# A change to a kernel

A Trainium2 kernel in raw Bass. Each change is traced through the code before it is run; then its result is given, and at the end why.

## The inputs

From the reference program:

~~~python
kernel_name = 'mk_decoder_postln_d2_seqx_r8_7c4b15'
~~~

The reference program's inputs, by name, type and shape:

~~~text
x: float32 [4, 256, 128]
ctx_1024: float32 [4, 256, 128]
L0_attn_W: float32 [128, 128]
L0_attn_ln_gamma: float32 [128]
L0_attn_ln_beta: float32 [128]
L0_attn_eta: float32 []
L0_attn_lam_logit: float32 []
L0_xattn_igate_kernel: float32 [384, 4]
L0_xattn_igate_bias: float32 [4]
L0_xattn_fgate_kernel: float32 [384, 4]
L0_xattn_fgate_bias: float32 [4]
L0_xattn_outnorm_scale: float32 [128]
L0_ffn_router_w: float32 [128, 14]
L0_ffn_w1: float32 [14, 128, 256]
L0_ffn_b1: float32 [14, 256]
L0_ffn_w2: float32 [14, 256, 128]
L0_ffn_b2: float32 [14, 128]
L1_attn_Wq: float32 [128, 128]
L1_attn_Wk: float32 [128, 128]
L1_attn_Wv: float32 [128, 128]
L1_attn_Wo: float32 [128, 128]
L1_attn_norm_w: float32 [16]
L1_xattn_Wq: float32 [128, 128]
L1_xattn_bq: float32 [128]
L1_xattn_Wk: float32 [128, 128]
L1_xattn_bk: float32 [128]
L1_xattn_Wv: float32 [128, 128]
L1_xattn_bv: float32 [128]
L1_xattn_Wo: float32 [128, 128]
L1_xattn_bo: float32 [128]
L1_ffn_w1_w: float32 [512, 128]
L1_ffn_w1_s: float32 [512]
L1_ffn_w2_w: float32 [512, 128]
L1_ffn_w2_s: float32 [512]
L1_ffn_h1_w: float32 [512, 512]
L1_ffn_h1_s: float32 [512]
L1_ffn_h2_w: float32 [512, 512]
L1_ffn_h2_s: float32 [512]
L1_ffn_w3_w: float32 [128, 512]
L1_ffn_w3_s: float32 [128]
~~~

## The kernel

This version passes the check below. Parts that the changes do not touch are left out, as marked.

~~~python
from contextlib import ExitStack
import numpy as np
import concourse.bass as bass
import concourse.mybir as mybir
F32 = mybir.dt.float32
BF16 = mybir.dt.bfloat16
I32 = mybir.dt.int32
U32 = mybir.dt.uint32
ALU = mybir.AluOpType
ACT = mybir.ActivationFunctionType
AX = mybir.AxisListType
P = 128
D = 128
NB = 4
S = 256
T = NB * S
NT = T // P
HALVES = S // P
DH = 8
C = 16
NJ = S // C
XH, XD = 4, 32
E, FF = 14, 256
NSEG = (T + E * (P - 1)) // P
LH, LD = 8, 16
AH, AD = 16, 8
HID = 512
LN_EPS = 1e-5
MASKED = -float(2 ** 15)
CONST = {}
# ... lines 31 to 57 left out
NCONST = max(b for _, b in CONST.values())
def decoder(nc, x, ctx, xT_d, ctxT_d, consts, cbf, w, out, upto=99):
    es = ExitStack()
    with es:
        def sb(name, shape, dt=F32):
            return es.enter_context(nc.sbuf_tensor(name, shape, dt))
        def sem(name):
            return es.enter_context(nc.semaphore(name))
        cst = sb("cst", [P, NCONST])
        def K(name):
            a, b = CONST[name]
            return cst[:, a:b]
# ... lines 70 to 81 left out
        ps = es.enter_context(nc.psum_tensor("ps", [P, 8, 512], F32))
# ... lines 83 to 129 left out
        xs_scr = nc.dram_tensor("xs_scr", [NSEG * P, D], F32, kind="Internal").ap()
        ys_scr = nc.dram_tensor("ys_scr", [NSEG * P, D], F32, kind="Internal").ap()
        u_scr = nc.dram_tensor("u_scr", [NB, S, D], F32, kind="Internal").ap()
        k_scr = nc.dram_tensor("k_scr", [NB, 3, AD, AH * S], BF16, kind="Internal").ap()
        block = es.enter_context(nc.Block())
        NPR = NB * NJ * (C - 1)
# ... lines 136 to 139 left out
        X = work[:, 4 * T:6 * T].rearrange("p (v t) -> p v t", v=2)
# ... lines 141 to 169 left out
        J_DVE = 8
# ... lines 171 to 179 left out
        N_LAGS = C - 1
# ... lines 181 to 238 left out
        def done(ins, wait=True):
            steps["n"] += 1
            ins.then_inc(v, 1)
            if wait:
                nc.vector.wait_ge(v, steps["n"])
        def rsqrt(src, n, first=0):
            e = nc.vector
            y, h, u = (a[:, first:first + n] for a in (rs_y, rs_h, rs_t))
            done(e.tensor_scalar(u.bitcast(I32), src.bitcast(I32), 1, None, ALU.logical_shift_right))
            done(e.tensor_scalar(y.bitcast(I32), u.bitcast(I32), -1.0, 1597463007.0, ALU.mult, ALU.add))
            done(e.scalar_tensor_tensor(h, src, -0.5, y, ALU.mult, ALU.mult))
            for i in range(3):
                done(e.tensor_tensor(u, h, y, ALU.mult))
                if i < 2:
                    done(e.scalar_tensor_tensor(h, u, 1.5, h, ALU.add, ALU.mult), wait=False)
                done(e.scalar_tensor_tensor(y, u, 1.5, y, ALU.add, ALU.mult))
        def norm_stats(src, stats_taken, first, last):
            e = nc.vector
            if not stats_taken:
                for n in range(first, last):
                    done(e.bn_stats(stats[:, n, :], src[:, n, :]), wait=(n == last - 1))
            for n in range(first, last):
                done(e.bn_aggr(mv[:, n, :], stats[:, n, :]), wait=(n == last - 1))
            done(e.tensor_scalar(rs_v[:, first:last], mv[:, first:last, 1], LN_EPS, None, ALU.add))
            rsqrt(rs_v[:, first:last], last - first, first)
        def layer_norm(src, dst, last_sem=None, stats_taken=False, first=0, last=NT):
            norm_stats(src, stats_taken, first, last)
            for n in range(first, last):
                i = nc.vector.tensor_scalar(dst[:, n, :], src[:, n, :], mv[:, n, 0:1], rs_y[:, n:n + 1],
                                            ALU.subtract, ALU.mult)
                if last_sem is None:
                    done(i, wait=(n == last - 1))
                else:
                    i.then_inc(last_sem, 1)
        def add_half(h, bank, other):
            e = nc.vector
            q = slice(4 * h, 4 * h + 4)
            done(e.tensor_tensor(zN[:, q, :], ps[:, bank, :].rearrange("p (n d) -> p n d", d=D), other[:, q, :], ALU.add))
            for n in range(4 * h, 4 * h + 4):
                done(e.bn_stats(stats[:, n, :], zN[:, n, :]), wait=(n == NT - 1))
        turns = {"pe": 0, "act": 0}
        def pe_turn(src, ready, base, banks=(6, 7), halves=(0, 1)):
            if 0 in halves:
                if turns["pe"]:
                    nc.tensor.wait_ge(xt_sb, 2 * turns["pe"])
                turns["pe"] += 1
            for h in halves:
                for n in range(4 * h, 4 * h + 4):
                    nc.tensor.wait_ge(ready, base + n + 1)
                    nc.tensor.transpose(ps[:, banks[h], (n % 4) * P:(n % 4 + 1) * P], src[:, n, :],
                                        K("ident")).then_inc(xt_ps, 1)
        def act_turn(dst, banks=(6, 7), halves=(0, 1)):
            turns["act"] += 0 in halves
            k = turns["act"] - 1
            for h in halves:
                nc.scalar.wait_ge(xt_ps, NT * k + 4 * (h + 1))
                nc.scalar.copy(dst[:, h * 512:(h + 1) * 512], ps[:, banks[h], :]).then_inc(xt_sb, 1)
        X_ps = [ps[:, 2 * a:2 * a + 2, :].rearrange("p b c -> p (b c)") for a in (0, 3)]
        def chunks(a, j0, j1):
            return a.rearrange("p (b j t) -> p b j t", b=NB, t=C)[:, :, j0:j1, :]
# ... lines 299 to 383 left out
            def k3(a, b):
                return kT[:, :].rearrange("p (c t) -> p c t", t=C)[:, :, a:b]
            def products(lag):
                if lag > 2:
                    e.wait_ge(n_ps, 2 * (lag - 2))
                e.tensor_tensor(prod[:, lag % 2, 0:2 * n_of[lag - 1]].rearrange("p (c t) -> p c t", c=NB * NJ),
                                k3(lag, C), k3(0, C - lag), ALU.mult).then_inc(pr_ok, 1)
# ... lines 391 to 501 left out
        N_IN = 6
        def inner_norm(e, first, last, step):
            e.wait_ge(ld_g0, 32)
            for n in range(first, last):
                step(e.tensor_scalar(aN[:, n, :], zN[:, n, :], mv[:, n, 0:1], rs_y[:, n:n + 1], ALU.subtract, ALU.mult),
                     n == last - 1)
            q = slice(first, last)
            step(e.tensor_tensor(aN[:, q, :], aN[:, q, :], g0[:, 0:1, :].broadcast_to([P, last - first, D]), ALU.mult))
            step(e.tensor_tensor(zN[:, q, :], aN[:, q, :], bN[:, q, :], ALU.add))
        def pool_inner_norm(e):
            e.wait_ge(in_stats, 1)
            count = [0]
            def step(i, wait=True):
                count[0] += 1
                i.then_inc(in_pool, 1)
                if wait:
                    e.wait_ge(in_pool, count[0])
            inner_norm(e, N_IN, NT, step)
        phases = {"sync": [], "pool": [pool_delta, pool_inner_norm], "act": [act_delta], "dve": [dve_delta, dve_delta_out], "pe": [pe_delta]}
        LATE = {}
        def turn(n_before):
            def pe(e):
                pe_turn(xN, ln_out, NT * n_before)
            def act(e):
                act_turn(xT)
            phases["pe"].append(pe)
            phases["act"].append(act)
# ... lines 529 to 545 left out
        CT = work[:, 6 * T + 768:6 * T + 768 + 4 * 384].rearrange("p (s c) -> p s c", s=4)
# ... lines 547 to 574 left out
        NXH = NB * XH
        def pool_mlstm(e):
            e.wait_ge(fs_ok, 1)
            e.wait_ge(fs_late, 1)
            e.memset(Va[:, :, :, XD:], 1.0).then_inc(va_ok, 1)
            e.memset(m3[:, :], 0.0).then_inc(va_ok, 1)
            e.wait_ge(ld_ctx, 48)
            e.tensor_copy(Va[:, :, :, 0:XD], ctxN[:, :, :].rearrange("p n (h k) -> p n h k", k=XD)).then_inc(va_ok, 1)
        def dve_mlstm_gates(e):
            e.wait_ge(ld_w1, 80)
            e.tensor_tensor(wgc[:, :], wg[:, 1, :], wg[:, 2, :], ALU.add).then_inc(gate_w, 1)
            e.wait_ge(gate_c, 1)
            done(e.tensor_tensor(gc[:, :, :], ps[:, 5, 0:64].rearrange("p (n g) -> p n g", n=NT),
                                 wgb[:, :].unsqueeze(1).broadcast_to([P, NT, 2 * XH]), ALU.add))
        def dve_mlstm(e):
            def one_head(h):
                e.tensor_scalar(Qz[:, h, :], xT[:, :], K("hm4")[:, h:h + 1], None, ALU.mult).then_inc(qz_ok, 1)
# ... lines 592 to 625 left out
            def weigh(k):
                e.wait_ge(s_ps, k + 1)
                e.wait_ge(d_sb, k + 1)
                if k >= 4 and k % 2 == 0:
                    e.wait_ge(pv_ps, k // 2 - 1)
                e.scalar_tensor_tensor(CT[:, k % 4, :], ps[:, 2 + k % 2, 0:384], float(XD) ** -0.5, Dm[:, k % 2, :],
                                       ALU.mult, ALU.mult).then_inc(ct_sb, 1)
            def normalise(b):
                e.wait_ge(t_ps, b + 1)
                tt = ps[:, 5, :].rearrange("p (f h k) -> p f h k", f=HALVES, h=XH)
                done(e.tensor_copy(nrm_s[:, :, 0:XH], tt[:, :, :, XD]))
                done(e.scalar_tensor_tensor(nrm_a[:, :, 0:XH], nrm_s[:, :, 0:XH], -1.0, nrm_s[:, :, 0:XH], ALU.mult, ALU.max))
                done(e.tensor_tensor(nrm_a[:, :, 0:XH], nrm_a[:, :, 0:XH], enm[:, :, XH * b:XH * b + XH], ALU.max))
                done(e.tensor_scalar(nrm_a[:, :, 0:XH], nrm_a[:, :, 0:XH], 1e-6, None, ALU.add))
                done(e.reciprocal(nrm_s[:, :, 0:XH], nrm_a[:, :, 0:XH]))
                e.tensor_tensor(aN[:, 2 * b:2 * b + 2, :].rearrange("p f (h k) -> p f h k", k=XD), tt[:, :, :, 0:XD],
                                nrm_s[:, :, 0:XH].unsqueeze(3).broadcast_to([P, HALVES, XH, XD]), ALU.mult).then_inc(h_sb, 1)
            g32 = aN[:, :, :].rearrange("p n (h k) -> p (n h) k", k=XD)
            b32 = bN[:, :, :].rearrange("p n (h k) -> p (n h) k", k=XD)
            G = NT * XH
# ... lines 646 to 682 left out
            def decays(k):
                b, h = divmod(k, XH)
                e.wait_ge(e_ps, k + 1)
                if k >= 2:
                    e.wait_ge(ct_sb, k - 1)
                e.activation(Dm[:, k % 2, 0:S], ps[:, k % 2, 0:S], ACT.Exp, bias=gg[:, 0, k:k + 1])
                e.activation(Dm[:, k % 2, S:], ps[:, k % 2, S:384], ACT.Exp, bias=gg[:, 1, k:k + 1]).then_inc(d_sb, 1)
            def take_out(b):
                e.wait_ge(pv_ps, XH // 2 * (b + 1))
                if b:
                    e.wait_ge(t_ps, b)
                e.copy(Oxs[:, :], ps[:, 4, :]).then_inc(o_sb, 1)
# ... lines 695 to 699 left out
        def pe_mlstm_gates(e):
            e.wait_ge(gate_w, 1)
            e.wait_ge(ld_ctx, 48)
            for n in range(NT):
                m = e.matmul(ps[:, 5, 8 * n:8 * n + 8], ctxT[:, n * P:(n + 1) * P], wgc[:, :], start=True, stop=True)
            m.then_inc(gate_c, 1)
        LATE.update(dve_gates=dve_mlstm_gates, pe_gates=pe_mlstm_gates)
        def pe_mlstm(e):
# ... lines 708 to 724 left out
            def logits(k):
# ... lines 726 to 728 left out
                E_ = ps[:, k % 2, :]
# ... lines 730 to 739 left out
            def mix(u):
                b, g = divmod(u, XH // 2)
                if g == 0 and b:
                    e.wait_ge(o_sb, b)
                e.wait_ge(ct_sb, 2 * (u + 1))
                for i in range(2):
                    e.matmul(ps[64 * i:64 * i + 64, 4, g * S:(g + 1) * S], Va[:, 2 * b, 2 * g + i, :],
                             CT[:, (2 * u + i) % 4, 0:S], start=True, stop=True)
                for i in range(2):
                    m = e.matmul(ps[64 * i:64 * i + 64, 4, g * S + P:(g + 1) * S], Va[:, 2 * b + 1, 2 * g + i, :],
                                 CT[:, (2 * u + i) % 4, S:384], start=False, stop=True, skip_group_check=True)
                m.then_inc(pv_ps, 1)
            def to_tokens(b):
                e.wait_ge(o_sb, b + 1)
                if b:
                    e.wait_ge(h_sb, b)
                else:
                    e.wait_ge(em_in, 1)
                for f in range(HALVES):
                    for g in range(2):
                        i = 2 * f + g
                        m = e.transpose(ps[:, 5, i * P:(i + 1) * P], Oxs[:, g * S + f * P:g * S + (f + 1) * P], K("ident"))
                m.then_inc(t_ps, 1)
# ... lines 763 to 827 left out
        def pool_moe(e):
            e.wait_ge(pos_ok, 1)
            e.wait_ge(ld_moe, 16 * 6)
            for n in range(NT):
                e.indirect_dma_start(xs_scr, bass.IndirectOffsetOnAxis(ap=pos[:, n:n + 1].bitcast(U32), axis=0),
                                     xN[:, n, :], None).then_inc(sorted_out, 16)
            LATE["pool_keys"](e)
            e.wait_ge(ys_out, 48)
            for n in range(NT):
                e.indirect_dma_start(aN[:, n, :], None, ys_scr,
                                     bass.IndirectOffsetOnAxis(ap=pos[:, n:n + 1].bitcast(U32), axis=0)).then_inc(y_in[n], 16)
# ... lines 839 to 853 left out
            def turn_in(s):
                if s % G3 == 0:
                    e.wait_ge(xs_in[s // G3], 16)
                if s >= 2:
                    e.wait_ge(xt2_sb, s - 1)
                e.transpose(ps[:, s % 2, 0:P], xs[:, s, :], K("ident")).then_inc(xt2_ps, 1)
            def layer1(s):
                e.wait_ge(xt2_sb, s + 1)
                e.wait_ge(w1_ok, s + 1)
                if s >= 2:
                    e.wait_ge(hT_ok, s - 1)
                for f in range(2):
                    m = e.matmul(ps[:, 2 + s % 2, f * P:(f + 1) * P], w1c[:, s % 4, f * P:(f + 1) * P], xsT[:, s, :],
                                 start=True, stop=True)
                m.then_inc(h_ps, 1)
            def layer2(s):
                e.wait_ge(hT_ok, s + 1)
                if s >= 2:
                    e.wait_ge(ys_ok, s - 1)
                k = e.value_load(eid[0:1, s:s + 1], min_val=0, max_val=E - 1)
                for f in range(2):
                    m = e.matmul(ps[:, 6 + s % 2, 0:D], hT[:, s % 4, f * P:(f + 1) * P],
                                 w2[:, f, bass.ds(k, 1), :].rearrange("p o d -> p (o d)"), start=(f == 0), stop=(f == 1))
                m.then_inc(y_ps, 1)
# ... lines 878 to 884 left out
        def act_moe(e):
            e.wait_ge(dl_ok, 1)
            e.activation(bN[:, 0, 0:NT * E].rearrange("p (n e) -> p n e", e=E), dl[:, :, :], ACT.Exp).then_inc(ex_ok, 1)
            LATE["act_keys"](e)
            for s in range(NSEG):
                e.wait_ge(h_ps, s + 1)
                if s >= 4:
                    e.wait_ge(y_ps, s - 3)
                for f in range(2):
                    i = e.activation(hT[:, s % 4, f * P:(f + 1) * P], ps[:, 2 + s % 2, f * P:(f + 1) * P], ACT.Gelu,
                                     bias=w1c[:, s % 4, FF + f:FF + f + 1])
                i.then_inc(hT_ok, 1)
# ... lines 897 to 934 left out
            def take_weights(s):
                if s >= 4:
                    e.wait_ge(hT_ok, s - 3)
                experts[s] = e.value_load(eid[0:1, s:s + 1], min_val=0, max_val=E - 1)
                e.tensor_copy(w1c[:, s % 4, :], w1[:, bass.ds(experts[s], 1), :].rearrange("p o f -> p (o f)")).then_inc(w1_ok, 1)
# ... lines 940 to 969 left out
        CL = work[:, 3 * T:6 * T].rearrange("p (s c) -> p s c", s=8)
# ... lines 971 to 986 left out
        NLH = NB * LH
        def pool_linear(e):
            e.wait_ge(pv_ps, NXH // 2)
            e.memset(Vl[:, :, :, LD:], 1.0).then_inc(vl_one, 1)
# ... lines 991 to 993 left out
            e.wait_ge(ld_l1, 16 * 12)
            e.wait_ge(ys_ok, NSEG)
            def project(b, bank):
                for i in range(2):
                    e.matmul(ps[:, bank + i, :], l1w[:, i, :], xT[:, b * 512:(b + 1) * 512], start=True, stop=True).then_inc(lq_ps, 1)
            project(0, 0)
            for n in range(NT):
                if n == NT // 2:
                    pe_turn(xN, ln_out, NT * 2, halves=(1,))
                    e.wait_ge(xt_sb, 6)
                m = e.matmul(ps[:, 4 + n // 4, (n % 4) * P:(n % 4 + 1) * P], xT[:, n * P:(n + 1) * P], l1w[:, 2, :],
                             start=True, stop=True)
            m.then_inc(lv_ps, 1)
            def scores(k):
                b, h = divmod(k, LH)
                if k >= 4:
                    e.wait_ge(lc_sb, k - 3)
                if k % (2 * LH) == 0:
                    e.wait_ge(lk_sb, k // (2 * LH) + 1)
                e.wait_ge(lz_ok, k + 1)
                c0 = b * S
                e.matmul(ps[:, k % 4, 0:S], KTs[:, c0:c0 + P], Qz[:, h, c0:c0 + S], start=True, stop=True)
                e.matmul(ps[:, k % 4, S:384], KTs[:, c0 + P:c0 + S], Qz[:, h, c0 + P:c0 + S],
                         start=True, stop=True).then_inc(ls_ps, 1)
            def mix(u):
                b, g = divmod(u, LH // 4)
                if g == 0 and b >= 2:
                    e.wait_ge(lo_sb, b - 1)
                e.wait_ge(lc_sb, 4 * (u + 1))
                if u == 0:
                    e.wait_ge(lv_sb, 1)
                for i in range(4):
                    e.matmul(ps[32 * i:32 * i + 32, 4 + b % 2, g * S:(g + 1) * S], Vl[:, 2 * b, 4 * g + i, :],
                             CL[:, (4 * u + i) % 8, 0:S], start=True, stop=True)
                for i in range(4):
                    m = e.matmul(ps[32 * i:32 * i + 32, 4 + b % 2, g * S + P:(g + 1) * S], Vl[:, 2 * b + 1, 4 * g + i, :],
                                 CL[:, (4 * u + i) % 8, S:384], start=False, stop=True, skip_group_check=True)
                m.then_inc(lo_ps, 1)
            def to_tokens(b):
                e.wait_ge(lo_sb, b + 1)
                e.wait_ge(lk_sb, 2)
                if b >= 2:
                    e.wait_ge(lh_sb, b - 1)
                for i in range(4):
                    f, g = divmod(i, 2)
                    m = e.transpose(ps[:, 6 + b % 2, i * P:(i + 1) * P], Osb[:, (b % 2) * 512 + g * S + f * P:(b % 2) * 512 + g * S + (f + 1) * P],
                                    K("ident"))
                m.then_inc(lt_ps, 1)
            for k in range(NLH):
                scores(k)
                if k == 3:
                    project(1, 6)
                if k % 4 == 1 and k > 4:
                    mix((k - 5) // 4)
                if k % LH == 4 and k > LH:
                    to_tokens(k // LH - 1)
            mix(NLH // 4 - 1)
            to_tokens(NB - 1)
        def pe_linear_out(e):
            e.wait_ge(lw_ok, 1)
            for n in range(NT):
                if n % 4 == 0:
                    e.wait_ge(xt_sb, 7 + n // 4)
                m = e.matmul(ps[:, 4 + n // 4, (n % 4) * P:(n % 4 + 1) * P], oT[:, n * P:(n + 1) * P], l1w[:, 3, :],
                             start=True, stop=True)
                if n % 4 == 3:
                    m.then_inc(ly_ps, 1)
        def act_linear(e):
            act_turn(xT, halves=(0,))
            e.wait_ge(lq_ps, 1)
            e.copy(Qs[:, 0:512], ps[:, 0, :]).then_inc(lq_sb, 1)
            e.wait_ge(lq_ps, 2)
            e.copy(KTs[:, 0:512], ps[:, 1, :]).then_inc(lk_sb, 1)
            act_turn(xT, halves=(1,))
            e.wait_ge(lv_ps, 1)
            e.wait_ge(vl_one, 1)
            e.copy(Vl[:, :, :, 0:LD], ps[:, 4:6, :].rearrange("p b (n h k) -> p (b n) h k", h=LH, k=LD)).then_inc(lv_sb, 1)
            e.wait_ge(lq_ps, 3)
            e.copy(Qs[:, 512:], ps[:, 6, :]).then_inc(lq_sb, 1)
            e.wait_ge(lq_ps, 4)
            e.copy(KTs[:, 512:], ps[:, 7, :]).then_inc(lk_sb, 1)
            e.wait_ge(kp_out, 16 * NB)
            for b in range(NB):
                e.wait_ge(lo_ps, LH // 4 * (b + 1))
                if b >= 2:
                    e.wait_ge(lt_ps, b - 1)
                e.copy(Osb[:, (b % 2) * 512:(b % 2) * 512 + 512], ps[:, 4 + b % 2, :]).then_inc(lo_sb, 1)
        def dve_linear(e):
            e.wait_ge(ld_l1, 16 * 12)
            e.tensor_scalar(l1w[:, 3, :], l1w[:, 3, :], nrm[:, :], None, ALU.mult).then_inc(lw_ok, 1)
            def one_head(k):
                b, h = divmod(k, LH)
                if h == 0:
                    e.wait_ge(lq_sb, b // 2 + 1)
                e.tensor_scalar(Qz[:, h, b * S:(b + 1) * S], Qs[:, b * S:(b + 1) * S], K("hm8")[:, h:h + 1], None,
                                ALU.mult).then_inc(lz_ok, 1)
            for k in range(LH):
                one_head(k)
            def normalise(b):
                e.wait_ge(lt_ps, b + 1)
                tt = ps[:, 6 + b % 2, :].rearrange("p (f h k) -> p f h k", f=HALVES, h=LH)
                su, ab = nrm_s[:, :, 0:LH], nrm_a[:, :, 0:LH]
                done(e.tensor_copy(su, tt[:, :, :, LD]))
                done(e.scalar_tensor_tensor(ab, su, -1.0, su, ALU.mult, ALU.max))
                done(e.tensor_scalar(ab, ab, 1.0, None, ALU.max))
                done(e.reciprocal(su, ab))
                e.tensor_tensor(aN[:, 2 * b:2 * b + 2, :].rearrange("p f (h k) -> p f h k", k=LD), tt[:, :, :, 0:LD],
                                su.unsqueeze(3).broadcast_to([P, HALVES, LH, LD]), ALU.mult).then_inc(lh_sb, 1)
            g16 = aN[:, :, :].rearrange("p n (h k) -> p (n h) k", k=LD)
            b16 = bN[:, :, :].rearrange("p n (h k) -> p (n h) k", k=LD)
            G = NT * LH
            def head_norm(b):
                q = slice(b * G // NB, (b + 1) * G // NB)
                e.wait_ge(lh_sb, b + 1)
                done(e.tensor_tensor(b16[:, q, :], g16[:, q, :], g16[:, q, :], ALU.mult))
                done(e.tensor_reduce(hs1[:, q], b16[:, q, :], AX.X, ALU.add))
            for k in range(NLH):
                e.wait_ge(ls_ps, k + 1)
                if k >= 8 and k % 4 == 0:
                    e.wait_ge(lo_ps, k // 4 - 1)
                e.tensor_tensor(CL[:, k % 8, :], ps[:, k % 4, 0:384], K("causal"), ALU.mult).then_inc(lc_sb, 1)
                if k + LH < NLH:
                    one_head(k + LH)
                if k % LH == 6 and k > LH:
                    normalise(k // LH - 1)
                if k % LH == 0 and k >= 2 * LH:
                    head_norm(k // LH - 2)
            head_norm(NB - 2)
            normalise(NB - 1)
            head_norm(NB - 1)
            done(e.tensor_scalar(rs_v[:, 0:G], hs1[:, 0:G], 1.0 / LD, LN_EPS, ALU.mult, ALU.add))
            rsqrt(rs_v[:, 0:G], G)
            for h in range(2):
                q = slice(h * G // 2, (h + 1) * G // 2)
                e.tensor_tensor(g16[:, q, :], g16[:, q, :], rs_y[:, q].unsqueeze(2).broadcast_to([P, G // 2, LD]),
                                ALU.mult).then_inc(lm_ok, NT // 2)
            for h in range(2):
                e.wait_ge(ly_ps, h + 1)
                add_half(h, 4 + h, xN)
            layer_norm(zN, xN, ln_out, stats_taken=True)
        def turn_heads(ready):
            phases["pe"].append(lambda e: pe_turn(aN, ready, 0))
            phases["act"].append(lambda e: act_turn(oT))
        if upto >= 3:
            phases["pool"].append(pool_linear)
            phases["act"].append(act_linear)
            phases["dve"].append(dve_linear)
            phases["pe"].append(pe_linear)
            turn_heads(lm_ok)
            phases["pe"] += [pe_linear_out, lambda e: LATE["values"](e)]
            turn(3)
        NR = 96
        ONES = float(np.array(0x3F803F80, np.uint32).view(np.float32))
        qf = work[:, 0:T]
        qr = work[:, T:2 * T]
        qp_early = work[:, 2 * T:3 * T + T // 2].bitcast(BF16).rearrange("p (c t) -> p c t", c=3)
        qp_last = arena[:, 14 * T:14 * T + 3 * S // 2].bitcast(BF16).rearrange("p (c t) -> p c t", c=3)
        def qp(c, b):
            return qp_early[:, c, b * S:(b + 1) * S] if b < NSLOT else qp_last[:, c, :]
        kf = work[:, 6 * T:7 * T]
        kr = work[:, 7 * T:8 * T]
        kp = work[:, 8 * T:9 * T + T // 2].bitcast(BF16).rearrange("p (c t) -> p c t", c=3)
        Qs_raw = [arena[:, 4 * T:6 * T], arena[:, 6 * T:8 * T], work[:, 6 * T:8 * T]]
        Ks_raw = [arena[:, 8 * T:10 * T], work[:, 9 * T:11 * T], work[:, 4 * T:6 * T]]
        NSLOT = 3
        Qt, Kt = ([a.bitcast(BF16).rearrange("p (h t) -> p h t", h=AH) for a in raw] for raw in (Qs_raw, Ks_raw))
        Vx = arena[:, 0:4 * T].rearrange("p (n h k) -> p n h k", n=NT, h=AH)
        Pb = work[:, 0:4 * T].rearrange("p (s c) -> p s c", s=8)
        Ox = work[:, 8 * T:9 * T]
        mS = sb("mS", [P, 2, 32])
        mt = sb("mt", [32, 2, P])
        mb = sb("mb", [32, 2, 3, P], BF16)
        xb = sb("xb", [P, NT, D])
        bq8 = sb("bq8", [P, 1])
        aq_ps = sem("aq_ps")
        av_ps = sem("av_ps")
        bq_ok = sem("bq_ok")
        aq_sb = sem("aq_sb")
        slot_clear = sem("slot_clear")
        av_sb = sem("av_sb")
        vx_one = sem("vx_one")
        qp_ok = [sem("qp_ok_first"), sem("qp_ok_rest")]
        pq_step = sem("pool_q_step")
        kp_ok = sem("kp_ok")
        kf_ps = sem("kf_ps")
        kstep = sem("k_split_step")
        slot_ld = [sem(f"slot_ld{i}") for i in range(NSLOT)]
        as_ps = sem("as_ps")
        as_used = sem("as_used")
        am_ps = sem("am_ps")
        am_parts = sem("am_parts")
        am_row = [sem("am_row0"), sem("am_row1")]
        at_ps = sem("at_ps")
        ap_sb = sem("ap_sb")
        ao_ps = sem("ao_ps")
        ao_sb = sem("ao_sb")
        ac_ps = sem("ac_ps")
        ah_sb = sem("ah_sb")
        ay_ps = sem("ay_ps")
        NSJ = 2 * AH // 2
        AHEAD = 3 * AH // 2
        SBANK = (0, 1, 7)
        HBANK = (7, 0)
        WIDE = NB * AH - AHEAD + 4
        def lbank(t):
            return 2 + t % 2 if t < WIDE else (2, 3, 0, 1)[t % 4]
        def pe_keys(e):
            e.wait_ge(ld_l1, 16 * 12)
            for b in range(2):
                m = e.matmul(ps[:, 6 + b, :], axw[:, 1, :], ctxT[:, b * 512:(b + 1) * 512], start=True, stop=True)
            m.then_inc(kf_ps, 1)
        def act_keys(e):
            e.wait_ge(kf_ps, 1)
            e.activation(kf, ps[:, 6:8, :].rearrange("p b c -> p (b c)"), ACT.Identity, bias=abq[:, 1:2]).then_inc(kf_ok, 1)
        def pool_keys(e):
            e.wait_ge(kf_ok, 1)
            n = 0
            for i in range(3):
                j = e.tensor_copy(kp[:, i, :], kf if i == 0 else kr)
                if i == 2:
                    j.then_inc(kp_ok, 1)
                    break
                j.then_inc(kstep, 1)
                e.wait_ge(kstep, n + 1)
                e.tensor_tensor(kr, kf if i == 0 else kr, kp[:, i, :], ALU.subtract).then_inc(kstep, 1)
                e.wait_ge(kstep, n + 2)
                n += 2
            e.wait_ge(kp_out, 16 * NB)
            e.memset(Qs_raw[2], 0.0).then_inc(slot_clear, 1)
            e.memset(Ks_raw[1], ONES).then_inc(slot_clear, 1)
        def sync_keys(e):
            e.wait_ge(kp_ok, 1)
            for b in range(NB):
                e.dma_start(k_scr[b].rearrange("c d (h t) -> (d h) c t", t=S),
                            kp[:, :, b * S:(b + 1) * S]).then_inc(kp_out, 16)
        def pool_softmax(e):
            e.wait_ge(lo_ps, NLH // 4)
            e.memset(Ks_raw[0], ONES).then_inc(slot_clear, 1)
            e.memset(Qs_raw[0], 0.0).then_inc(slot_clear, 1)
            e.memset(Vx[:, :, :, AD:], 1.0).then_inc(vx_one, 1)
            e.memset(Qs_raw[1], 0.0).then_inc(slot_clear, 1)
            e.memset(Ks_raw[2], ONES).then_inc(slot_clear, 1)
        def pe_values(e):
            for n in range(NT):
                m = e.matmul(ps[:, 2 + n // 4, (n % 4) * P:(n % 4 + 1) * P], ctxT[:, n * P:(n + 1) * P], axw[:, 2, :],
                             start=True, stop=True)
            m.then_inc(av_ps, 1)
        def pe_softmax(e):
            for b in range(2):
                e.wait_ge(xt_sb, 9 + b)
                e.matmul(ps[:, b, :], axw[:, 0, :], xT[:, b * 512:(b + 1) * 512], start=True, stop=True).then_inc(aq_ps, 1)
            e.wait_ge(av_sb, 1)
            e.wait_ge(aq_sb, 2)
            def score(s):
                b, r = divmod(s, NSJ)
                f, hp = divmod(r, AH // 2)
                if s >= 3:
                    e.wait_ge(as_used, s - 2)
                for h in range(2):
                    m = e.matmul(ps[:, SBANK[s % 3], h * S:(h + 1) * S], Qt[b % NSLOT][0:NR, 2 * hp + h, f * P:(f + 1) * P],
                                 Kt[b % NSLOT][0:NR, 2 * hp + h, :], start=True, stop=True)
                m.then_inc(as_ps, 1)
            def turn_max(b):
                e.wait_ge(as_used, NSJ * (b + 1))
                if b >= 2:
                    e.wait_ge(ah_sb, 2 * (b - 2) + 1)
                e.transpose(ps[0:32, 6, 0:P], mS[:, b % 2, :], K("ident")).then_inc(am_ps, 1)
            def logits(t):
                b, h = divmod(t, AH)
                if t < WIDE + 2:
                    if t >= 2:
                        e.wait_ge(ap_sb, t - 1)
                elif t < WIDE + 4:
                    e.wait_ge(as_used, NB * NSJ)
                else:
                    e.wait_ge(ap_sb, t - 3)
                if h == 0:
                    e.wait_ge(am_row[b % 2], 48 * (b // 2 + 1))
                for f in range(HALVES):
                    m = e.matmul(ps[:, lbank(t), f * S:(f + 1) * S], Kt[b % NSLOT][:, h, f * P:(f + 1) * P], Qt[b % NSLOT][:, h, :],
                                 start=True, stop=True)
                m.then_inc(at_ps, 1)
            def mix(u, f):
                b, g = divmod(u, AH // 4)
                if f == 0:
                    e.wait_ge(ap_sb, 4 * (u + 1))
                    if g == 0 and b:
                        e.wait_ge(ao_sb, b)
                for i in range(4):
                    m = e.matmul(ps[32 * i:32 * i + 32, 4 + g // 2, (g % 2) * S:(g % 2 + 1) * S], Vx[:, 2 * b + f, 4 * g + i, :],
                                 Pb[:, (4 * u + i) % 8, f * S:(f + 1) * S], start=(f == 0), stop=(f == 1))
                if f == 1:
                    m.then_inc(ao_ps, 1)
            def to_tokens(b, f):
                e.wait_ge(ao_sb, b + 1)
                if b or f:
                    e.wait_ge(ah_sb, 2 * b + f)
                e.wait_ge(am_parts, 3 * min(b + 2 + f, NB))
                for g in range(4):
                    m = e.transpose(ps[:, 6, g * P:(g + 1) * P], Ox[:, g * S + f * P:g * S + (f + 1) * P], K("ident"))
                m.then_inc(ac_ps, 1)
            for t in range(-AHEAD, NB * AH):
                s = t + AHEAD
                if s < NB * NSJ:
                    if s % NSJ == 0:
                        b = s // NSJ
                        e.wait_ge(slot_ld[b % NSLOT], 16 * 9 * (b // NSLOT + 1))
                    score(s)
                if s % NSJ == 1 and 0 < s // NSJ <= NB:
                    turn_max(s // NSJ - 1)
                if t >= 0:
                    logits(t)
                    if t % 4 in (1, 2) and t > 4:
                        mix((t - 5) // 4, t % 4 - 1)
                    if t % AH in (6, 10) and t > AH:
                        to_tokens(t // AH - 1, (t % AH - 6) // 4)
            mix(NB * AH // 4 - 1, 0)
            mix(NB * AH // 4 - 1, 1)
            pe_turn(aN, ah_sb, 0, HBANK, (0,))
            to_tokens(NB - 1, 0)
            to_tokens(NB - 1, 1)
            project_out(e, 0)
            pe_turn(aN, ah_sb, 0, HBANK, (1,))
            project_out(e, 1)
        def project_out(e, h):
            e.wait_ge(xt_sb, 11 + h)
            for n in range(4 * h, 4 * h + 4):
                m = e.matmul(ps[:, 2 + n // 4, (n % 4) * P:(n % 4 + 1) * P], oT[:, n * P:(n + 1) * P], axw[:, 3, :],
                             start=True, stop=True)
            m.then_inc(ay_ps, 1)
        def act_softmax(e):
            e.wait_ge(bq_ok, 1)
            for i in range(2):
                e.wait_ge(aq_ps, i + 1)
                e.activation(qf[:, i * 512:(i + 1) * 512], ps[:, i, :], ACT.Identity, bias=bq8[:, :],
                             scale=float(AD) ** -0.5).then_inc(aq_sb, 1)
            for t in range(NB * AH):
                e.wait_ge(at_ps, t + 1)
                if t >= 8 and t % 4 == 0:
                    e.wait_ge(ao_ps, t // 4 - 1)
                if t == 0:
                    e.wait_ge(pq_step, 2 * (NB - 2) + 1)
                if t == 2:
                    e.wait_ge(qp_ok[1], 3 * (NB - 1))
                e.activation(Pb[:, t % 8, :], ps[:, lbank(t), :], ACT.Exp).then_inc(ap_sb, 1)
                if t % AH == 2 and t > AH:
                    take(e, t // AH - 1)
            take(e, NB - 1)
        def take(e, b):
            e.wait_ge(ao_ps, AH // 4 * (b + 1))
            if b:
                e.wait_ge(ac_ps, 2 * b)
            e.copy(Ox[:, :], ps[:, 4:6, :].rearrange("p b c -> p (b c)")).then_inc(ao_sb, 1)
        def split_queries(e, b, parts, wait_rest):
            t = slice(b * S, (b + 1) * S)
            e.wait_ge(aq_sb, b // 2 + 1)
            for c in range(3):
                src = (qf if c == 0 else qr)[:, t]
                e.tensor_copy(qp(c, b), src).then_inc(parts, 1)
                if c < 2:
                    e.wait_ge(parts, parts_so_far(b) + c + 1)
                    wait_rest(e.tensor_tensor(qr[:, t], src, qp(c, b), ALU.subtract), c)
        def parts_so_far(b):
            return 3 * max(b - 1, 0)
        def pool_queries(e):
            e.wait_ge(ld_l1, 16 * 12)
            for b in range(1, NB):
                def wait_rest(i, c):
                    i.then_inc(pq_step, 1)
                    e.wait_ge(pq_step, 2 * (b - 1) + c + 1)
                split_queries(e, b, qp_ok[1], wait_rest)
            e.tensor_tensor(xb[:, :, :], xN[:, :, :], abr[:, 1:2, :].broadcast_to([P, NT, D]), ALU.add).then_inc(pq_step, 1)
        def dve_softmax(e):
            e.wait_ge(ld_l1, 16 * 12)
            e.tensor_scalar(bq8[:, :], abq[:, 0:1], float(AD) ** -0.5, None, ALU.mult).then_inc(bq_ok, 1)
            split_queries(e, 0, qp_ok[0], lambda i, c: done(i))
            e.wait_ge(vx_one, 1)
            e.wait_ge(av_ps, 1)
            for f in range(2):
                i = e.tensor_tensor(Vx[:, 4 * f:4 * f + 4, :, 0:AD],
                                    ps[:, 2 + f, :].rearrange("p (n h k) -> p n h k", h=AH, k=AD),
                                    abr[:, 0, :].rearrange("p (h k) -> p h k", k=AD).unsqueeze(1).broadcast_to([P, 4, AH, AD]),
                                    ALU.add)
            i.then_inc(av_sb, 1)
            def maxima(s):
                b, r = divmod(s, NSJ)
                f, hp = divmod(r, AH // 2)
                e.wait_ge(as_ps, s + 1)
                if r == 0 and b >= 2:
                    e.wait_ge(am_ps, b - 1)
                e.tensor_reduce(mS[:, b % 2, 4 * hp + f:4 * hp + f + 3:2], ps[:, SBANK[s % 3], :].rearrange("p (h k) -> p h k", h=2),
                                AX.X, ALU.max, negate=True).then_inc(as_used, 1)
            def parts_of_max(b):
                e.wait_ge(am_ps, b + 1)
                if b >= 2:
                    e.wait_ge(am_row[b % 2], 48 * (b // 2))
                o = mb[:, b % 2]
                done(e.tensor_copy(mt[:, 0, :], ps[0:32, 6, 0:P]))
                for i in range(3):
                    e.tensor_copy(o[:, i, :], mt[:, min(i, 1), :]).then_inc(am_parts, 1)
                    if i < 2:
                        e.wait_ge(am_parts, 3 * b + i + 1)
                        done(e.tensor_tensor(mt[:, 1, :], mt[:, i, :], o[:, i, :], ALU.subtract))
            def normalise(b, f):
                e.wait_ge(ac_ps, 2 * b + f + 1)
                tt = ps[:, 6, :].rearrange("p (h k) -> p h k", h=AH)
                done(e.reciprocal(nrm_s[:, f, :], tt[:, :, AD]))
                e.tensor_tensor(aN[:, 2 * b + f, :].rearrange("p (h k) -> p h k", k=AD), tt[:, :, 0:AD],
                                nrm_s[:, f, :].unsqueeze(2).broadcast_to([P, AH, AD]), ALU.mult).then_inc(ah_sb, 1)
            for b in range(NB):
                for r in range(NSJ):
# ... lines 1405 to 1417 left out
        PAIRS_Q = ((0, 3), (1, 2), (2, 1))
        PAIRS_K = ((0, 3), (0, 2), (0, 1))
        def sync_softmax(e):
            def load_keys(b):
                row = 0
                for c, n in PAIRS_K:
                    e.dma_start(Kt[b % NSLOT][row:row + n * AD, :, :].rearrange("p h t -> p (h t)"),
                                k_scr[b, c:c + n].rearrange("c d n -> (c d) n")).then_inc(slot_ld[b % NSLOT], 16)
                    row += n * AD
            def load_queries(b):
                row = 0
                for c, n in PAIRS_Q:
                    e.wait_ge(qp_ok[min(b, 1)], parts_so_far(b) + c + 1)
                    for _ in range(n):
                        e.dma_start(Qt[b % NSLOT][row:row + AD, :, :], qp(c, b)).then_inc(slot_ld[b % NSLOT], 16)
                        row += AD
# ... lines 1434 to 1440 left out
            def load_max(b):
                for i in range(3):
                    e.wait_ge(am_parts, 3 * b + i + 1)
                    e.dma_start(Qt[b % NSLOT][NR + i:NR + i + 1, :, :].rearrange("o h (f t) -> o (h f) t", f=2),
                                mb[:, b % 2, i, :]).then_inc(am_row[b % 2], 16)
            load_max(0)
            load_max(1)
            for b in range(NSLOT, NB):
                e.wait_ge(at_ps, AH * (b - NSLOT + 1))
                load_keys(b)
                load_queries(b)
# ... lines 1452 to 1520 left out
        def dve_ffn(e):
            e.wait_ge(ld_ffn, 16 * 7)
            e.tensor_tensor(fw3[:, :, :], fw3[:, :, :], fs3[:, :].unsqueeze(1).broadcast_to([P, 4, D]), ALU.mult).then_inc(fw3_ok, 1)
            for j in range(8):
                e.wait_ge(u_ps, j + 1)
                e.wait_ge(sg_ok, j + 1)
                e.scalar_tensor_tensor(fa[:, j // 4, j % 4, :], ps[:, 2 * (j % 4) + 1, :], fsc[:, 1, j % 4:j % 4 + 1],
                                       sg[:, j % 4, :], ALU.mult, ALU.mult).then_inc(h1_ok, 1)
            for h in range(2):
                e.wait_ge(fy_ps, h + 1)
                add_half(h, h, xN)
            layer_norm(zN, xN, ln_out, stats_taken=True)
# ... lines 1533 to 1536 left out
        def sync_tail(e):
            for h in range(2):
                e.wait_ge(ln_out, NT * (N_NORMS - 1) + 4 * (h + 1))
                e.dma_start(out.rearrange("(n p) d -> p n d", p=P)[:, 4 * h:4 * h + 4, :], xN[:, 4 * h:4 * h + 4, :]).then_inc(fin, 16)
            e.wait_ge(fin, 32)
            for q, n in final_loads:
                e.wait_ge(q, n)
        final_loads = [(ld_ctx, 48), (ld_w1, 80), (ld_moe, 16 * 6), (ld_l1, 16 * 12), (ld_ffn, 16 * 7)]
        N_NORMS = min(upto, 5) + 1
        @block.sync
        def _(e):
            sync_program(e)
        @block.gpsimd
        def _(e):
            for f in phases["pool"]:
                f(e)
        @block.scalar
        def _(e):
            for f in phases["act"]:
                f(e)
        @block.vector
        def _(e):
            for f in phases["dve"]:
                f(e)
        @block.tensor
        def _(e):
            for f in phases["pe"]:
                f(e)
LAST = 99
def _arrays(inputs):
    def by_width(a):
        return np.swapaxes(a.reshape(a.shape[:-1] + (AH, AD)), -1, -2).reshape(a.shape)
    g = {k: np.asarray(a) for k, a in inputs.items()}
    p = np.arange(P)
# ... lines 1571 to 1578 left out
    return {
# ... lines 1580 to 1590 left out
        "loT": c(g["L1_attn_Wo"].T), "norm_w": c(np.tile(g["L1_attn_norm_w"], LH)[:, None]),
# ... lines 1592 to 1598 left out
def _program(nc, arrays, mybir_, upto=99):
    a = {n: nc.dram_tensor("in_" + n, v.shape, mybir_.dt.from_np(v.dtype), kind="ExternalInput").ap()
         for n, v in arrays.items()}
    out = nc.dram_tensor("out_y", (T, D), F32, kind="ExternalOutput").ap()
    fixed = ("x", "ctx", "xT", "ctxT", "consts", "cbf")
    decoder(nc, a["x"], a["ctx"], a["xT"], a["ctxT"], a["consts"], a["cbf"],
            {n: v for n, v in a.items() if n not in fixed}, out, upto)
def kernel(**inputs):
    import concourse.bacc as _bacc
    from concourse import mybir as _mybir
    from concourse.bass_utils import run_bass_kernel_spmd as _run
    arrays = _arrays(inputs)
    nc = _bacc.Bacc("TRN2", target_bir_lowering=False, num_devices=1)
    _program(nc, arrays, _mybir)
    r = _run(nc, [{"in_" + n: v for n, v in arrays.items()}], core_ids=[0])
    return np.asarray(r.results[0]["out_y"]).reshape(NB, S, D)
~~~

## The check

Each version is built for the chip and then run in the instruction-level simulator with its race detector on. The run must end, and the outputs must be finite and agree with the reference within bounds. A version can fail by a data race, a semaphore race, a deadlock, NaN or inf, wrong values, a read of memory that it has not written, or a refusal by the build. The simulator fills memory that was never written with NaN and refuses most reads of bytes that still belong to an earlier tile. The race detector takes semaphore waits and drains, with what follows from them, as order. Queue order serves between TensorE's matmuls and transposes, except in the row-tile case below; on another engine it does not order a compute instruction's write after an earlier compute instruction's read, whatever the distance. It also counts as data races, when nothing orders them, two engines on one PSUM bank and 32-partition quadrant, reads included; two matmuls from different row tiles of one tiling mode into one bank and quadrant; and two Pool instructions in which different Q7 cores both read or both write the same 16 partitions, the cores being counted from each operand's start partition. A wait on an engine's compute instruction covers its earlier compute instructions. Most reads of SBUF or PSUM bytes last written under another tensor's name are refused, padding included.

## Change 1, to the kernel above

~~~diff
--- before.py
+++ after.py
@@ -1191,7 +1191,7 @@
         ah_sb = sem("ah_sb")
         ay_ps = sem("ay_ps")
         NSJ = 2 * AH // 2
-        AHEAD = 3 * AH // 2
+        AHEAD = 22
         SBANK = (0, 1, 7)
         HBANK = (7, 0)
         WIDE = NB * AH - AHEAD + 4
~~~

### Trace

1. The diff has one hunk. `AHEAD = 3 * AH // 2` (24 with AH = 16) becomes 22. Three things read it: `WIDE = NB * AH - AHEAD + 4` goes from 44 to 46, which feeds `lbank` and the waits in `logits`; the PE loop starts at t = -22; and `s = t + AHEAD` shifts every `score` and `turn_max` two trips later against `logits`, `mix` and `to_tokens`. Touched: PSUM banks 0 to 3, 6 and 7, and semaphores as_used, am_ps, am_parts, ap_sb, ac_ps, ah_sb, slot_ld. No shape or space changes.

2. Does the bank map move? `lbank` gives `2 + t % 2` below WIDE, else `(2, 3, 0, 1)[t % 4]`. At t = 44 and 45, now on the first branch, it gives 2 and 3; the old table entries [0] and [1] were also 2 and 3. From t = 46 (entry 0, then 1, 2, 3) nothing differs. The map is the same for every t.

3. The waits in `logits` do move. The branch `t < WIDE + 2` now covers t up to 47, so t = 46 (bank 0) waits ap_sb >= 45 and t = 47 (bank 1) waits ap_sb >= 46, with no as_used wait of their own. Is bank 0 still being read by the maxima of score 63 (63 % 3 = 0, issued at t = 41)? `turn_max(3)` falls at s = 65, t = 43, and starts with `e.wait_ge(as_used, NSJ * (b + 1))`, which is 64. PE therefore passes as_used = 64 before t = 46.

4. At t = 48 the wait is as_used only, on bank 2, last read by exp 44 (ap_sb 45). The PE queue already waited ap_sb >= 46 at t = 47, which also covers t = 49 on bank 3 (exp 45). At t = 50 bank 0 needs ap_sb 47 and `t - 3` is 47. The bank reuse holds.

5. First trips: t = -22 gives s = 0 with slot_ld[0] >= 144. `turn_max(0)` is at s = 17, t = -5, and `logits(0)` at t = 0 wants am_row[0] >= 48, three parts of batch 0. The producer is issued earlier on PE. Likewise `turn_max(1)` at s = 33, t = 11, precedes `logits(16)`, which wants am_row[1] >= 48.

6. Middle trips: `to_tokens` runs for t % 16 in (6, 10), t > 16. It waits `am_parts, 3 * min(b + 2 + f, NB)`. At t = 22 it is (b, f) = (0, 0): am_parts >= 6, so `parts_of_max(1)`, which needs am_ps >= 2, given at t = 11. That producer is ahead of the wait.

7. At t = 26 it is (0, 1): am_parts >= 3 * min(3, 4) = 9. Each `parts_of_max` gives three increments, so 9 needs `parts_of_max(2)`, which begins `e.wait_ge(am_ps, b + 1)`, i.e. am_ps >= 3. The only printed increment of am_ps is in `turn_max`, one per call. When is the third call? The condition `s % NSJ == 1 and 0 < s // NSJ <= NB` calls `turn_max(2)` at s = 49. With AHEAD = 22 that is t = 27, one trip after t = 26.

8. Count with the old constant: s = 49 was t = 25, ahead of the wait at t = 26. Now PE stands in `to_tokens(0, 1)` at t = 26 with am_ps at 2, DVE cannot pass `parts_of_max(2)`, and am_parts stops at 6. PE runs its queue in order, so `turn_max(2)` is never reached.

9. Can anything else raise am_parts to 9? Its printed increments lie only in `parts_of_max`. The DVE call loop (lines 1405 to 1417) is left out, but wherever it calls `parts_of_max(2)`, that function waits for am_ps 3. The place of the calls cannot break the cycle.

10. Remaining places: score 48 at t = 26 wants slot_ld[0] >= 288, loaded after at_ps >= 16, which PE gives at t = 15. Whether the unprinted DVE order also clashes earlier, around `parts_of_max(0)` or `normalise(0, 0)`, cannot be told; such a clash would again be a hang. Up to t = 26, banks 2 and 3 keep their ap_sb waits and bank 6 its am_parts waits, so no race is met first.

11. Weighing: the cycle PE (am_parts 9) to DVE (am_ps 3) to PE's later `turn_max(2)` is certain on every schedule. The forecast is a deadlock in the softmax phase at t = 26.

Verdict before the run: it deadlocks (chance of passing: 2 in 100).

### Result

The version deadlocked.

~~~text
DeadlockException: Deadlock detected!
simulate(): machine quiescent with 18 timeline(s) still parked — deadlock:
  Core 0: DVE waits for PE, PE waits for DVE.
  Core 0: DVE is stuck at I-2742 (EventSemaphore, just before kernel.py:1391): am_ps (Sem236) is 2 and must be >= 3. PE I-5404 (Matmult, kernel.py:1260) would add 1, but comes 7 instructions after I-5395, where PE is stuck; 1 more instruction would add to it.
  Core 0: PE is stuck at I-5395 (Matmult, kernel.py:1293): am_parts (Sem237) is 6 and must be >= 9. DVE I-2745 (TensorCopy, kernel.py:1393) would add 1, but comes 2 instructions after I-2742, where DVE is stuck; 5 more instructions would add to it.
  Core 0: ACT is stuck at I-834 (Activation, kernel
~~~

## Trying a fix

Steps 7 and 8 found it: PE's am_parts 6 of 9 is `to_tokens(0, 1)`, DVE's am_ps 2 of 3 is `parts_of_max(2)`; the message is cut at ACT. Moving both `to_tokens` trips two later restores their order against scores, and mends `to_tokens(1, 1)` at t = 42 too.

~~~diff
--- before.py
+++ after.py
@@ -1306,6 +1306,6 @@
                     if t % 4 in (1, 2) and t > 4:
                         mix((t - 5) // 4, t % 4 - 1)
-                    if t % AH in (6, 10) and t > AH:
-                        to_tokens(t // AH - 1, (t % AH - 6) // 4)
+                    if t % AH in (8, 12) and t > AH:
+                        to_tokens(t // AH - 1, (t % AH - 8) // 4)
             mix(NB * AH // 4 - 1, 0)
             mix(NB * AH // 4 - 1, 1)
~~~

`turn_max(2)` at t = 27 now falls between `to_tokens(0, 0)` at 24 and `to_tokens(0, 1)` at 28; `turn_max(3)` at 43 falls between 40 and 44. These stand against the scores as with AHEAD = 24, so the unprinted DVE order should fit. `take(b)` waits ac_ps 2 * b, still given earlier on PE. What remains is risk from logits two scores sooner, in am_row and the unprinted sync loads; it looks small. Chance of passing: 90 in 100.

The patched version passed the check.

The run confirms that the order of waits now closes without a hang and that the outputs agree; the patched version was not run on a chip. The patch cures the fault: `turn_max(2)` and `turn_max(3)` now come ahead of the waits that need them, and AHEAD stays 22. It gives up two trips of `to_tokens`' earlier place against logits and mix. That the left-out DVE order fits was the forecast's guess.

## Why change 1 failed

The deciding rule is the code's wait order on one queue: an engine cannot reach an increment that stands behind its own wait. With `AHEAD` at 24, `turn_max(2)` and `turn_max(3)` fell at t = 25 and 41, one trip ahead of their waits. A chip would hang too: the Trainium skill's debugging page gives unsatisfiable semaphore waits as a cause of hangs, and its TensorE page says matmuls start in program order.

The trace in hindsight. The forecast was right. Step 7 decided it, by the trips of the wait and of its producer, and step 8 closed the cycle. Step 10 left open whether the unprinted DVE call order clashes earlier; the first result settles that, since the queues stopped at the forecast pair of waits. Step 9 met the same omitted loop, but argued from the printed wait inside `parts_of_max`, so nothing rested on a guess. The trace did not go on to the second place of the same fault: `to_tokens(1, 1)` at t = 42 waits for am_parts 12, which needs `turn_max(3)` at t = 43. The patch puts that pair in order too.

To carry over. When a change shifts one software-pipelined stage against another on an in-order queue, tabulate for each wait the trip in which its producer is issued on that same queue, directly or through another engine, including the order of calls inside one trip.
